# A change to a kernel

A Trainium2 kernel in Tile. Each change is traced through the code before it is run; then its result is given, and at the end why.

## The inputs

The reference program's inputs, by name, type and shape:

~~~text
x: float32 [64, 32, 256]
ctx_512: float32 [64, 257, 64]
L0_xattn_Wq: float32 [256, 256]
L0_xattn_Wkv_expand: float32 [512, 64]
L0_xattn_Wout: float32 [256, 256]
L0_attn_g_norm: float32 [256]
L0_attn_Wq: float32 [256, 2048]
L0_attn_Wkv: float32 [256, 256]
L0_attn_Wout: float32 [2048, 256]
L0_attn_g_out: float32 [256]
L0_ffn_Wr: float32 [16, 256]
L0_ffn_br: float32 [16]
L0_ffn_W1: float32 [1024, 256]
L0_ffn_W2: float32 [256, 1024]
L1_xattn_Wq: float32 [2048, 256]
L1_xattn_w_kc_q: float32 [16, 128, 192]
L1_xattn_w_kc_kv: float32 [16, 128, 64]
L1_xattn_W_qr: float32 [16, 192, 64]
L1_xattn_W_kr: float32 [16, 64, 64]
L1_xattn_Wo: float32 [256, 2048]
L1_attn_Wq: float32 [16, 256, 16]
L1_attn_bq: float32 [16, 16]
L1_attn_Wk: float32 [4, 256, 16]
L1_attn_bk: float32 [4, 16]
L1_attn_Wv: float32 [4, 256, 16]
L1_attn_bv: float32 [4, 16]
L1_ffn_router_w: float32 [256, 8]
L1_ffn_gate_w: float32 [8, 256, 512]
L1_ffn_up_w: float32 [8, 256, 512]
L1_ffn_down_w: float32 [8, 512, 256]
~~~

## The kernel

This version passes the check below. Parts that the changes do not touch are left out, as marked.

~~~python
from contextlib import ExitStack
import concourse.bass as bass
import concourse.tile as tile
from concourse import mybir
from concourse._compat import with_exitstack
F32 = mybir.dt.float32
AF = mybir.ActivationFunctionType
ALU = mybir.AluOpType
AX = mybir.AxisListType
PSUM = bass.MemoryType.PSUM
P = 128
B, S, D = 64, 32, 256
NT = B * S // P
NG = NT // 4
KC = D // P
NKV, DC = 257, 64
NH = 16
# ... lines 18 to 20 left out
DP = D + 4
# ... lines 22 to 27 left out
V_GOUT, V_BR, V_BV, V_GN, V_BQ, V_BK = 0, 256, 272, 336, 338, 340
V_N = 342
def bc(ap, axis, n):
    shape = list(ap.shape)
    shape.insert(axis, n)
    return ap.unsqueeze(axis).to_broadcast(shape)
@with_exitstack
def perceiver_kernel(ctx: ExitStack, tc: tile.TileContext, a: dict, out: bass.AP):
    nc = tc.nc
    const = ctx.enter_context(tc.tile_pool(name="const", bufs=1))
    xtp = ctx.enter_context(tc.tile_pool(name="xtp", bufs=2))
    xnp = ctx.enter_context(tc.tile_pool(name="xnp", bufs=4))
# ... lines 40 to 49 left out
        return pool.tile(shape, F32, name=name)
    def sm(name, shape):
        return small.tile(shape, F32, tag=name.split("_")[0], name=name)
    cst = const.tile([P, C_N], F32, name="cst")
    xf = [const.tile([P, DP], F32, tag=f"x{t}", name=f"x{t}") for t in range(NT)]
    xs = [x[:, :D] for x in xf]
# ... lines 56 to 67 left out
    for o in range(KC):
        nc.sync.dma_start(
            a_kv[0:DC, o * P : (o + 1) * P].rearrange("p (r z) -> p r z", r=4),
# ... lines 71 to 74 left out
    def load_ctxa(g):
        src_ = a["ctxa"].rearrange("d (t c) -> d t c", c=P)[:, 4 * g : 4 * g + 4, :]
        nc.sync.dma_start(ctxa[0:DC, 4 * g : 4 * g + 4, :], src_)
        nc.sync.dma_start(ctxa[DC:P, 4 * g : 4 * g + 4, 0:64], src_[:, :, 64:P])
# ... lines 79 to 81 left out
    vec = const.tile([P, V_N], F32, name="vec")
    nc.sync.dma_start(vec, a["vecs"])
    for t in range(4, NT):
        nc.sync.dma_start(xs[t], a["x"][t * P : (t + 1) * P, :])
    for g in range(1, NG):
# ... lines 87 to 91 left out
    m4 = cst[:, C_M4 : C_M4 + 4]
    caus = cst[:, C_CAUS : C_CAUS + S]
    desc = cst[:, C_DESC : C_DESC + 16]
    pad = const.tile([P, DP], F32, name="pad")
    nc.vector.memset(pad, 0.0)
    nc.vector.memset(pad[:, D : D + 1], 2.0 * B * S)
    srt = dram.tile([NR, DP], F32, name="srt")
# ... lines 99 to 106 left out
    def rstd_of(mv, n, name, power=False):
        if power:
            rs = sm(f"lnr_{name}", [P, n])
            nc.gpsimd.tensor_scalar(rs, mv[:, :, 1], EPS, None, ALU.add)
            nc.gpsimd.tensor_tensor(rs, rs, mhalf[:, 0:n], ALU.pow)
            return rs
        ve = sm(f"lnv_{name}", [P, n])
        nc.vector.tensor_scalar_add(ve, mv[:, :, 1], EPS)
        sd = sm(f"lns_{name}", [P, n])
        nc.scalar.activation(sd, ve, AF.Sqrt)
        rs = sm(f"lnr_{name}", [P, n])
        nc.vector.reciprocal(rs, sd)
        return rs
    def stats(mv_slot, src, name):
# ... lines 121 to 159 stand in the diff
            tp = ps.tile([P, 512], F32, tag="mm", name=f"tp_{name}{g}_{k}")
            for i in range(4):
                nc.tensor.transpose(
                    tp[:, i * P : (i + 1) * P], xn[i][:, k * P : (k + 1) * P], ident
                )
            if gain is None:
                nc.scalar.copy(xT[:, k, :], tp)
            else:
                nc.scalar.activation(xT[:, k, :], tp, AF.Copy, scale=gain[:, k : k + 1])
        return xT
    def transposed_part(xn, xT, ps, k, name):
        tp = ps.tile([P, 512], F32, tag="mm", name=f"tp_{name}_{k}")
        for i in range(4):
            nc.tensor.transpose(tp[:, i * P : (i + 1) * P], xn[i][:, k * P : (k + 1) * P], ident)
        nc.scalar.copy(xT[:, k, :], tp)
    def softmax_rows(s_ps, t, work, name):
        s = work.tile([P, NH, S], F32, tag="s", name=f"s_{name}{t}")
        nc.vector.scalar_tensor_tensor(
            s.rearrange("p (r h) k -> p r (h k)", r=4),
            s_ps[:, :, :P],
            0.25,
            bc(caus4, 1, 4),
            ALU.mult,
            ALU.add,
        )
# ... lines 185 to 196 stand in the diff
        for c in range(4):
            nc.tensor.transpose(pt[:, c * P : (c + 1) * P], sf[:, c * P : (c + 1) * P], ident)
        pT = work.tile([P, 4, P], F32, tag="pT", name=f"pT_{name}{t}")
        nc.scalar.copy(pT.rearrange("p c q -> p (c q)"), pt)
        return pT
    mask2 = const.tile([P, 2], F32, name="mask2")
    nc.vector.tensor_reduce(
        mask2, m8.rearrange("p (r w) -> p w r", r=4), AX.X, ALU.add
    )
    caus4 = const.tile([P, P], F32, name="caus4")
    nc.vector.tensor_copy(caus4.rearrange("p (h k) -> p h k", h=4), bc(caus, 1, 4))
    def by_pairs(dst, src_):
        for k in range(KC):
            for o in range(KC):
                nc.sync.dma_start(
# ... lines 212 to 219 stand in the diff
                    rs = slice(32 * r, 32 * r + 32)
# ... lines 221 to 227 stand in the diff
                    )
        return s_ps
    gn = vec[:, V_GN : V_GN + KC]
    latT = {}
    keys = {}
    mbw = ExitStack()
    mbp = mbw.enter_context(tc.tile_pool(name="mbp", bufs=8))
    wb0 = ExitStack()
    kvp = wb0.enter_context(tc.tile_pool(name="wB0", bufs=2))
    def keys_norm(g):
        latT[g] = ln_group(g, "b", twice=True, act=True, power=g == 0)
    def keys_turn(g, ps):
        latT[g] = transposed(latT[g], ps, g, "b", gain=gn)
    def keys_of(g, ps, part):
        xT = latT[g]
        if part == 0:
            keys[g] = kvp.tile([P, 4, D], F32, tag="kv", name=f"kvb{g}"), sm(f"ssk_b{g}", [P, 4])
        kv, ssk = keys[g]
        for i in range(2 * part, 2 * part + 2):
            kv_ps = ps.tile([P, D], F32, tag="mm", name=f"kvp{g}_{i}")
# ... lines 248 to 255 left out
            nc.scalar.copy(kv[:, i, :], kv_ps)
            junk = kvp.tile([P, P], F32, tag="junk", name=f"junkb{g}_{i}")
            nc.scalar.activation(junk, kv[:, i, :P], AF.Square, accum_out=ssk[:, i : i + 1])
        if part == 1:
            sk = sm(f"sk_b{g}", [P, 4])
            nc.scalar.activation(sk, ssk, AF.Sqrt, bias=keps, scale=1.0 / 16.0)
            rk = sm(f"rk_b{g}", [P, 4])
            nc.vector.reciprocal(rk, sk)
# ... lines 264 to 266 left out
    def turn_keys(g, ps):
        kv = keys[g]
        kT_ps = ps.tile([P, 512], F32, tag="mm", name=f"kTp{g}")
        for i in range(4):
            nc.tensor.transpose(kT_ps[:, i * P : (i + 1) * P], kv[:, i, :P], ident)
        kT = kvp.tile([P, 512], F32, tag="kT", name=f"kTb{g}")
        nc.vector.tensor_copy(kT, kT_ps)
        keys[g] = kT, kv
    with tc.tile_pool(name="wA", bufs=2) as work, tc.tile_pool(
# ... lines 276 to 282 stand in the diff
        nc.sync.dma_start(b_kv, a["b_wkv"].rearrange("(k p) o -> p k o", p=P))
        b_o = weight(wabp, "b_o", [P, NH, D])
        nc.sync.dma_start(b_o, a["b_wo"].rearrange("(h p) o -> p h o", p=P))
        c_1 = weight(wcp, "c_1", [P, KC, 1024])
        nc.sync.dma_start(c_1, a["c_w1T"].rearrange("(k p) o -> p k o", p=P))
# ... lines 288 to 291 left out
        feats, sc, vals, turned, ctxo = {}, {}, {}, {}, {}
        def group(g, part):
            if g >= NG:
                return
            if g not in feats:
                qT = work.tile([P, KC, 512], F32, tag="qT", name=f"qTa{g}")
# ... lines 298 to 304 stand in the diff
                if part == 1:
                    q_ps = ps2.tile([P, 512], F32, tag="mm", name=f"qa{g}_{o}")
                    for k in range(KC):
                        nc.tensor.matmul(
                            q_ps, a_q[:, k, osl], xT[:, k, :], start=(k == 0), stop=(k == KC - 1)
                        )
                    nc.scalar.copy(qT[:, o, :], q_ps)
                if part == 2:
                    k_ps = ps2.tile([P, 512], F32, tag="mm", name=f"ka{g}_{o}")
                    nc.tensor.matmul(
                        k_ps,
                        a_kv[0:DC, osl],
                        ctxa[0:DC, 4 * g : 4 * g + 4, :],
# ... lines 318 to 320 left out
                    for w in range(2):
                        nc.scalar.activation(
                            kd[:, o, :, w, :],
                            k_ps.rearrange("p (b k) -> p b k", b=16),
                            AF.Copy,
                            scale=mask2[:, w : w + 1],
                        )
# ... lines 328 to 336 stand in the diff
            v_ps = [ps2.tile([P, 512], F32, tag="mm", name=f"va{t}_{z}") for z in range(2)]
            for jj in range(2):
                for z in range(2):
                    zs = slice(64 * z, 64 * z + 64)
                    for r in range(4):
                        nc.tensor.matmul(
                            v_ps[z][32 * r : 32 * r + 32, jj * D : (jj + 1) * D],
                            ctxa[zs, t, jj * S : (jj + 1) * S],
                            a_kv[zs, D : 2 * D],
                            start=True,
                            stop=True,
                            tile_position=(64 * z, 32 * r),
                        )
            for z in range(2):
                for jj in range(2):
                    nc.vector.tensor_tensor(
                        vd[:, 2 * z + jj],
                        v_ps[z][:, jj * D : (jj + 1) * D].rearrange(
                            "p (c h d) -> p c h d", c=4, h=4
                        ),
                        bc(bc(m4, 2, 16), 1, 4),
                        ALU.mult,
                    )
        def gather(t):
            pT, vd = turned.pop(t), vals.pop(t)
            o_ps = ps1.tile([P, KC, P], F32, tag="o", name=f"oa{t}")
            for j in range(4):
                for c in range(4):
                    p0 = 64 * (c % 2)
                    nc.tensor.matmul(
                        o_ps[p0 : p0 + 64, c // 2, j * S : (j + 1) * S],
                        vd[:, j, c].rearrange("p h d -> p (h d)"),
                        pT[:, c, j * S : (j + 1) * S],
                        start=True,
                        stop=True,
                    )
            oT = ctxo[t] = work.tile([P, KC, P], F32, tag="oT", name=f"oTa{t}")
            nc.scalar.copy(oT, o_ps)
        def project(t):
            oT = ctxo.pop(t)
            y_ps = ps1.tile([P, D], F32, tag="o", name=f"ya{t}")
            for k in range(KC):
                nc.tensor.matmul(
                    y_ps, oT[:, k, :], a_o[:, k, :], start=(k == 0), stop=(k == KC - 1)
                )
            nc.vector.tensor_add(xs[t], xs[t], y_ps)
# ... lines 383 to 392 stand in the diff
            12: [lambda: keys_of(0, ps2, 0)],
            13: [lambda: keys_of(0, ps2, 1)],
            15: [lambda: turn_keys(0, ps2)],
        }
        for t in range(NT + 2):
            if t + 1 < NT:
                score(t + 1)
            if t > 1:
                project(t - 2)
# ... lines 402 to 411 stand in the diff
    maskd = [dram.tile([16, 512], F32, name=f"maskd{g}") for g in range(NG)]
    choice = {}
    def choose_norm(g, act=True):
        choice[g] = ln_group(g, "r", act=act)
    def choose_turn(g, ps, work):
        xn = choice[g]
        xT = choice[g] = work.tile([P, KC, 512], F32, tag="xTr", name=f"xTr{g}", bufs=1)
        for k in range(KC):
            tp = ps.tile([P, 512], F32, tag="mm", name=f"tpr{g}_{k}")
            for i in range(4):
                nc.tensor.transpose(
                    tp[:, i * P : (i + 1) * P], xn[i][:, k * P : (k + 1) * P], ident
                )
            nc.scalar.copy(xT[:, k, :], tp)
        return xT
    def choose_blocks(g, ps, work):
        xT = choice[g]
        lg = work.tile([P, 4, 16], F32, tag="lg", name=f"lgc{g}", bufs=1)
        l_ps = ps.tile([P, 4, 16], F32, tag="mm", name=f"lpc{g}")
# ... lines 431 to 439 left out
        nc.vector.tensor_tensor(lg, l_ps, bc(vec[:, V_BR : V_BR + 16], 1, 4), ALU.add)
        mx = sm(f"mxc_{g}", [P, 4])
        nc.vector.tensor_reduce(mx, lg, AX.X, ALU.max)
        nc.vector.tensor_tensor(lg, lg, bc(mx, 2, 16), ALU.subtract)
        nc.scalar.activation(lg, lg, AF.Exp)
        su = sm(f"suc_{g}", [P, 4])
        nc.vector.tensor_reduce(su, lg, AX.X, ALU.add)
        ri = sm(f"ric_{g}", [P, 4])
        nc.vector.reciprocal(ri, su)
        nc.vector.tensor_tensor(lg, lg, bc(ri, 2, 16), ALU.mult)
        mask = work.tile([P, 4, 16], F32, tag="mask", name=f"maskc{g}", bufs=1)
        choice[g] = lg, mx, mask
    def choose_best(g, work, rounds):
        lg, mx, mask = choice[g]
        for r in rounds:
            nc.vector.tensor_reduce(mx, lg, AX.X, ALU.max)
            eq = work.tile([P, 4, 16], F32, tag="eq", name=f"eqc{g}_{r}", bufs=1)
            nc.vector.tensor_tensor(eq, lg, bc(mx, 2, 16), ALU.is_equal)
            nc.vector.tensor_tensor(eq, eq, bc(desc, 1, 4), ALU.mult)
            m2 = sm(f"m2c_{g}_{r}", [P, 4])
            nc.vector.tensor_reduce(m2, eq, AX.X, ALU.max)
# ... lines 461 to 470 left out
        mT_ps = ps.tile([16, 512], F32, tag="mm", name=f"mTp{g}")
# ... lines 472 to 476 left out
    def spread_to(mb, g, f):
        src = maskd[g].rearrange("(f z) t -> z f t", z=2)
# ... lines 479 to 524 left out
    def fetch(t, work):
        ct = work.tile([P, 2, NKV], F32, tag="rct", name=f"rct{t}", bufs=1)
        rt = work.tile([P, 2, NKV], F32, tag="rrt", name=f"rrt{t}", bufs=1)
        for z in range(2):
            src = a["ctxT"][:, 4 * t + 2 * z : 4 * t + 2 * z + 2, :]
# ... lines 530 to 553 left out
    with tc.tile_pool(name="wB", bufs=2) as work, tc.tile_pool(
        name="psB", bufs=1, space=PSUM
    ) as ps1, tc.tile_pool(name="psB2", bufs=2, space=PSUM) as ps2, tc.manual_schedule(
        engines={
# ... lines 558 to 562 left out
    ):
# ... lines 564 to 585 left out
        def query_part(n_):
# ... lines 587 to 590 left out
                queries[pair] = work.tile([P, NH, 256], F32, tag="qT", name=f"qTb{pair}")
            qT = queries[pair]
            xT = latT[pair // 2]
            c0 = 256 * (pair % 2)
            q_ps = ps2.tile([P, 2, 256], F32, tag="mm", name=f"qb{pair}_{h2}")
# ... lines 596 to 616 left out
        def similar(t):
            g, i = divmod(t, 4)
            kT = keys[g][0]
            qT, q2 = queries[t // 2], squares.pop(t)
            s_ps = ps1.tile([P, 512], F32, tag="S", name=f"Sb{t}")
# ... lines 622 to 642 left out
        def scale(t):
            s_ps, rq = sims[t]
            nc.vector.reciprocal(rq, rq)
            pT = sims[t] = work.tile([P, 512], F32, tag="pT", name=f"pTb{t}")
            nc.vector.tensor_tensor(pT, s_ps, rq, ALU.mult)
        def power(t):
            nc.scalar.activation(sims[t], sims[t], AF.Exp)
        def share(t):
            pT = sims[t]
            den = ps1.tile([P, 512], F32, tag="W", name=f"denb{t}", bufs=4)
            nc.tensor.matmul(den, blk, pT, start=True, stop=True)
            rd = work.tile([P, 512], F32, tag="rq", name=f"rdb{t}")
            nc.vector.reciprocal(rd, den)
            nc.vector.tensor_tensor(pT, pT, rd, ALU.mult)
        def gather(t):
            g, i = divmod(t, 4)
            kv, pT = keys[g][1], sims.pop(t)
            oT = ctxo[t] = work.tile([P, NH, P], F32, tag="oT", name=f"oTb{t}", bufs=1)
            av = [ps1.tile([P, 512], F32, tag="W", name=f"avb{t}_{j}", bufs=4) for j in range(4)]
            for j in range(4):
                jsl = slice(j * S, (j + 1) * S)
                nc.tensor.matmul(av[j], kv[jsl, i, P:], pT[jsl, :], start=True, stop=True)
            for j in range(4):
                jsl = slice(j * S, (j + 1) * S)
                avr = av[j].rearrange("p (h q) -> p h q", h=NH)
                if j % 2 == 0:
                    nc.vector.tensor_copy(oT[:, :, jsl], avr)
                else:
                    nc.scalar.copy(oT[:, :, jsl], avr)
# ... lines 672 to 678 left out
        def norm_stats(t):
            mv = sm(f"lnm_bo{t}", [P, 1, 2])
            stats(mv[:, 0, :], outs[t], f"bo{t}")
            ve = sm(f"lnv_bo{t}", [P, 1])
# ... lines 683 to 686 left out
        def norm_out(t):
            y_ps, mv, sd = outs.pop(t)
            rs = sm(f"lnr_bo{t}", [P, 1])
# ... lines 690 to 697 left out
        for n_ in range(AHEAD):
# ... lines 699 to 701 left out
        steps = {}
# ... lines 703 to 731 left out
        def spread(g):
            mb = []
            for f in range(8):
                mb.append(mbp.tile([P, 512], F32, tag="mb", name=f"mb{g}_{f}"))
# ... lines 736 to 795 left out
    with tc.tile_pool(name="wC", bufs=2) as work, tc.tile_pool(
        name="psC", bufs=2, space=PSUM
    ) as ps2, tc.manual_schedule(
        engines={mybir.EngineType.PE, mybir.EngineType.Activation}
    ):
# ... lines 801 to 920 left out
        xT = xT_c1
        rot0 = d_context(
            0, w1.tile([P, 4, NKV], F32, name="ct_d0"), w1.tile([P, 4, 2, DC], F32, name="na_d0")
        )
        for g in range(1, NG):
            hs = []
            for f in range(8):
                hs.append(work.tile([P, 512], F32, tag="h", name=f"hc{g}_{f}", bufs=9))
                hidden(g, f, xT, mb[f], hs[f], ps2, "h")()
            if g == 1:
                mb = spread(2)
                xn = ln_group(2, "c", power=True)
# ... lines 933 to 935 left out
            if g == 3:
                xn = ln_group(0, "d", power=True)
# ... lines 938 to 943 left out
            for i in range(4):
                output(g, hs, i, ps2, "y")
                if (g, i) == (1, 1):
                    xT = transposed(xn, ps2, 2, "c")
# ... lines 948 to 952 left out
                if g == 3 and i == 0:
                    latT[0] = transposed(xn, ps2, 0, "d")
# ... lines 955 to 964 left out
    with mbw, wd1:
# ... lines 966 to 968 left out
        with tc.tile_pool(name="wD", bufs=2) as work, tc.tile_pool(
            name="psD", bufs=1, space=PSUM
        ) as ps1, tc.tile_pool(
            name="psD2", bufs=2, space=PSUM
        ) as ps2, tc.manual_schedule(engines={mybir.EngineType.PE}):
# ... lines 974 to 987 stand in the diff
                        q_ps,
                        (e_q if part == 1 else e_k)[:, k, o * P : (o + 1) * P],
                        xT[:, k, :],
                        start=(k == 0),
                        stop=(k == KC - 1),
                    )
                if part == 1:
                    nc.scalar.activation(
                        qT[:, o, :], q_ps, AF.Identity, bias=e_b[:, 0, o : o + 1]
                    )
                else:
                    for w in range(2):
                        nc.scalar.activation(
                            kd[:, o, :, w, :],
                            q_ps.rearrange("p (b k) -> p b k", b=16),
                            AF.Identity,
                            scale=mask2[:, w : w + 1],
                            bias=e_bk[:, o, w : w + 1],
# ... lines 1006 to 1017 left out
            nc.vector.tensor_reduce(of4, ident.rearrange("p (z k) -> p z k", k=4), AX.X, ALU.add)
            nc.vector.tensor_reduce(
                maskj, of4.rearrange("p (r j) -> p j r", r=4)[:, 0:4], AX.X, ALU.add
# ... lines 1021 to 1025 left out
            def last_part(t, o_ps):
                for r in range(4):
                    rs = slice(32 * r, 32 * r + 32)
                    nc.tensor.matmul(
                        o_ps[rs, 1, 0:S],
                        plast[t % 3][rs, :],
                        ident[rs, rs],
# ... lines 1033 to 1049 left out
                    queries[gh] = work.tile([P, 8, 8, S], F32, tag="qT", name=f"qTd{gh}")
                d_queries(gh, r2, ps1, "mm")
            def score(b):
                ct = rot[b // 4][0]
                qT = queries[b // 8]
                probs[b] = pb = work.tile([P, 2, 2, NKV], F32, tag="pp", name=f"pp{b}", bufs=3)
                for u in range(2):
                    s_ps = ps2.tile([P, 2, 512], F32, tag="S", name=f"Sd{b}_{u}")
# ... lines 1058 to 1070 left out
                    for hh in range(2):
                        nc.scalar.activation(
# ... lines 1073 to 1075 left out
                            bias=nm[:, hh : hh + 1],
# ... lines 1077 to 1088 left out
            def turn(b):
                pT = work.tile([P, 2, 512], F32, tag="pT", name=f"pTd{b}")
                for c in range(2):
# ... lines 1092 to 1101 left out
                    else:
                        nc.vector.tensor_copy(pT[:, c, :], pt)
                o_ps = ps1.tile([P, 2, 256], F32, tag="o", name=f"od{b}")
                if b % 4 == 0 and b > 0:
                    last_part(b // 4 - 1, o_ps)
                del probs[b]
                probsT[b] = pT, o_ps
            def gather(b):
                t, j = divmod(b, 4)
                if j == 0:
                    ctxo[t] = work.tile([P, 8, P], F32, tag="co", name=f"co{t}")
                na, (pT, o_ps) = rot[t][1], probsT.pop(b)
                for c in range(2):
                    for hh in range(2):
                        nc.tensor.matmul(
                            o_ps[64 * hh : 64 * hh + 64, 0, :],
                            na[:, j, c, :],
                            pT[:, c, hh * 256 : (hh + 1) * 256],
                            start=(c == 0),
                            stop=(c == 1),
                        )
                nc.vector.tensor_copy(
                    ctxo[t][:, :, j * S : (j + 1) * S],
                    o_ps[:, 0, :].rearrange("p (r q) -> p r q", r=8),
                )
            def project(t):
                co = ctxo.pop(t)
                y_ps = ps1.tile([P, D], F32, tag="mm", name=f"yd{t}")
# ... lines 1130 to 1133 left out
                nc.tensor.matmul(
                    y_ps,
                    lastT.pop(t).rearrange("p j q -> p (j q)"),
# ... lines 1137 to 1140 left out
                nc.vector.tensor_add(xs[t], xs[t], y_ps)
# ... lines 1142 to 1145 left out
            steps, lat = {}, {}
            for g in range(1, NG):
                b0 = 16 * (g - 1)
                steps[b0 + 1] = lambda g=g: lat.update({g: ln_group(g, "d", power=g == 3)})
                def half(k, g=g):
                    if k == 0:
                        latT[g] = xtp.tile([P, KC, 512], F32, tag="xT", name=f"xT_d{g}")
                    transposed_part(lat[g], latT[g], ps1, k, f"d{g}")
# ... lines 1154 to 1162 stand in the diff
                    else e_features(0, z // KC, z % KC, ps1)
                )
            for b in range(NB + 2):
                if b % 4 == 1 and b // 4 + 2 < NT:
                    rotated(b // 4 + 2)
# ... lines 1168 to 1173 left out
                if 1 <= b <= NB:
                    gather(b - 1)
                if b % 4 == 3 or b == NB - 2:
                    r0 = b // 4 * NE * P if b % 4 == 3 else NE * B * S
                    nc.sync.dma_start(
                        srt[r0 : r0 + NE * P].rearrange("(j p) c -> p j c", p=P), bc(pad, 1, NE)
                    )
                if b in steps:
                    steps[b]()
# ... lines 1183 to 1188 left out
                elif b == NB:
                    last_part(NT - 1, ps1.tile([P, 2, 256], F32, tag="o", name="odl"))
                if b == 40:
                    nc.gpsimd.tensor_tensor(e_bk, bc(e_b[:, 1], 2, 2), bc(mask2, 1, KC), ALU.mult)
                if b == 16:
# ... lines 1194 to 1196 left out
                    for k in range(KC):
                        for z in range(4):
                            o, w = divmod(z, 2)
# ... lines 1200 to 1208 left out
                    for z, v0 in enumerate((V_BQ, V_BK)):
# ... lines 1210 to 1217 left out
                    e_v = wep.tile([P, KC, DC], F32, name="e_v")
# ... lines 1219 to 1223 left out
    for e in range(NE):
        for n_, (key, k_) in enumerate((("f_wg", KC), ("f_wu", KC), ("f_wd", 4))):
            nc.sync.dma_start(
                fw[:, e * FE + n_ * 1024 : e * FE + n_ * 1024 + 1024].rearrange(
# ... lines 1228 to 1248 left out
    cum = w1.tile([P, NT + 1, NE], F32, name="cum")
    nc.vector.memset(cum[:, 0, :], 0.0)
    slots = w1.tile([P, NT], mybir.dt.uint32, name="slots")
    for t in range(NT):
        nc.gpsimd.tensor_copy(xf[t][:, D : D + 1], token[:, t : t + 1])
# ... lines 1254 to 1263 stand in the diff
            if part == 0:
                e_group_start(g)
                for k in range(KC):
                    transposed_part(lat.pop(g) if k else lat[g], feats[g][2], ps2, k, f"e{g}")
# ... lines 1268 to 1343 stand in the diff
            for k in range(KC):
                tp = ps2.tile([P, 512], F32, tag="mm", name=f"tpf{ts[0]}_{k}")
                for i in range(len(ts)):
                    nc.tensor.transpose(
                        tp[:, i * P : (i + 1) * P], xn[i][:, k * P : (k + 1) * P], ident
                    )
                nc.scalar.copy(xT[:, k, : len(ts) * P], tp[:, : len(ts) * P])
        def route(ts):
            n_, t0 = len(ts), ts[0]
            xT = rows.pop(ts)
            l_ps = ps2.tile([P, n_, NE], F32, tag="mm", name=f"lpf{t0}")
            for i in range(n_):
# ... lines 1356 to 1363 left out
            rt = sm(f"rtf_{t0}", [P, n_, NE])
            nc.scalar.activation(rt, l_ps, AF.Exp, scale=-1.0)
            nc.vector.tensor_scalar_add(rt, rt, 1.0)
            nc.vector.reciprocal(rt, rt)
            mx = sm(f"mxf_{t0}", [P, n_])
            nc.vector.tensor_reduce(mx, rt, AX.X, ALU.max)
            nc.vector.tensor_tensor(rt, rt, bc(mx, 2, NE), ALU.is_equal)
            nc.vector.tensor_tensor(rt, rt, bc(desc[:, 0:NE], 1, n_), ALU.mult)
            m2 = sm(f"m2f_{t0}", [P, n_])
            nc.vector.tensor_reduce(m2, rt, AX.X, ALU.max)
            nc.vector.tensor_tensor(
                oh[:, t0 : t0 + n_, :], rt, bc(m2, 2, NE), ALU.is_equal
            )
            for i, t in enumerate(ts):
                nc.vector.tensor_add(cum[:, t + 1, :], cum[:, t, :], oh[:, t, :])
                nc.gpsimd.tensor_copy(xf[t][:, D + 1 : D + 2], mx[:, i : i + 1])
        def send(ts):
            n_ = len(ts)
            gs = slice(ts[0], ts[0] + n_)
            rank = ps2.tile([P, n_ * NE], F32, tag="mm", name=f"rank{ts[0]}")
# ... lines 1384 to 1389 left out
            sl = sm(f"slr_{ts[0]}", [P, n_, NE])
            nc.vector.tensor_tensor(
                sl, rank.rearrange("p (t e) -> p t e", e=NE), bc(base, 1, n_), ALU.add
            )
            nc.vector.tensor_tensor(sl, sl, oh[:, gs, :], ALU.mult)
            slf = sm(f"slf_{ts[0]}", [P, n_])
            nc.vector.tensor_reduce(slf, sl, AX.X, ALU.add)
            nc.vector.tensor_copy(slots[:, gs], slf)
            for t in ts:
                d = nc.gpsimd.indirect_dma_start(
                    out=srt,
                    out_offset=bass.IndirectOffsetOnAxis(ap=slots[:, t : t + 1], axis=0),
                    in_=xf[t],
                    in_offset=None,
                ).ins
                for e in sent:
                    tc.declare_no_dep(d, e.name, reason="rows of different tokens")
                sent.append(d)
        def count():
            cnt = ps2.tile([P, NE], F32, tag="mm", name="cnt")
            nc.tensor.matmul(cnt, one, cum[:, NT, :], start=True, stop=True)
            n_t = w1.tile([P, NE, NT], F32, name="n_t")
            nc.vector.tensor_tensor(n_t, bc(cnt, 2, NT), bc(n128, 1, NE), ALU.is_gt)
            tiles = w1.tile([P, NE], F32, name="tiles")
            nc.vector.tensor_reduce(tiles, n_t, AX.X, ALU.add)
            nc.vector.tensor_scalar_mul(tiles, tiles, float(P))
            last = w1.tile([P, NE], F32, name="last")
            nc.vector.tensor_tensor_scan(last, one[:, 0:NE], tiles, 0.0, ALU.mult, ALU.add)
            L = NE - 1
            te = w1.tile([P, NS, L], F32, name="te")
            nc.vector.tensor_tensor(te, bc(ntile, 2, L), bc(last[:, 0:L], 1, NS), ALU.is_ge)
            tef = w1.tile([P, NS], F32, name="tef")
            nc.vector.tensor_reduce(tef, te, AX.X, ALU.add)
            nc.vector.tensor_tensor(te, te, bc(tiles[:, 0:L], 1, NS), ALU.mult)
            row = w1.tile([P, NS], F32, name="row")
            nc.vector.tensor_reduce(row, te, AX.X, ALU.add)
            nc.vector.tensor_sub(row, ntile, row)
            nc.vector.scalar_tensor_tensor(row, tef, float(B * S), row, ALU.mult, ALU.add)
# ... lines 1428 to 1434 left out
        for g in range(3):
            for z, step in enumerate((route_norm, route_turn, route, send)):
                routing[4 * g + 5 + z] = [(step, tuple(range(4 * g, 4 * g + 4)))]
        most, rest = (12, 13, 14), (15,)
        routing[15].append((route_norm, most))
        routing[16] += [(route_turn, most), (route_norm, rest)]
# ... lines 1441 to 1461 stand in the diff
    we0.close()
    with tc.tile_pool(name="wF", bufs=2) as work:
        landed = mybir.DependencyInfo(mybir.DependencyClass.Sync, mybir.DependencyReason.DATA)
        with tc.tile_pool(name="psF", bufs=2, space=PSUM) as ps2, tc.manual_schedule(
            engines={mybir.EngineType.PE}
        ):
            def fetch_rows(j):
                r = work.tile([P, DP], F32, tag="r", name=f"r{j}", bufs=4)
                row = nc.sync.value_load(rowi[0:1, j : j + 1], min_val=0, max_val=NR - P)
                ld = nc.sync.dma_start(r, srt[bass.ds(row, P), :]).ins
                for d in sent:
                    tc.add_manual_dep(ld, d.name, landed, reason="rows of any token")
                xn = work.tile([P, D], F32, tag="xn", name=f"xns{j}")
                nc.vector.tensor_scalar(
                    xn, r[:, :D], r[:, D + 2 : D + 3], r[:, D + 3 : D + 4], ALU.mult, ALU.add
# ... lines 1477 to 1480 left out
                for k in range(KC):
                    nc.tensor.transpose(tp[:, k, :], xn[:, k * P : (k + 1) * P], ident)
                xT = work.tile([P, KC, P], F32, tag="xTs", name=f"xTs{j}")
                nc.scalar.copy(xT, tp)
# ... lines 1485 to 1527 left out
            for j in range(NS + 1):
# ... lines 1529 to 1543 left out
                if j > 0:
                    r, ti, _ = rows_of.pop(j - 1)
# ... lines 1546 to 1630 left out
~~~

## The check

Each version is built for the chip and then run in the instruction-level simulator with its race detector on. The run must end, and the outputs must be finite and agree with the reference within bounds. A version can fail by a data race, a semaphore race, a deadlock, NaN or inf, wrong values, a read of memory that it has not written, or a refusal by the build. The simulator fills memory that was never written with NaN and refuses most reads of bytes that still belong to an earlier tile. Tile gives a tile its slot at its first write; tiles of one tag take their slots in the order in which the code first writes them, while other ready work may be reordered; a deadlock over slots is found when the kernel is built. The race detector takes semaphore waits and drains, with what follows from them, as order. Queue order serves between TensorE's matmuls and transposes, except in the row-tile case below; on another engine it does not order a compute instruction's write after an earlier compute instruction's read, whatever the distance. It also counts as data races, when nothing orders them, two engines on one PSUM bank and 32-partition quadrant, reads included; two matmuls from different row tiles of one tiling mode into one bank and quadrant; and two Pool instructions in which different Q7 cores both read or both write the same 16 partitions, the cores being counted from each operand's start partition. A wait on an engine's compute instruction covers its earlier compute instructions. Most reads of SBUF or PSUM bytes last written under another tensor's name are refused, padding included.

## Change 1, to the kernel above

~~~diff
--- before.py
+++ after.py
@@ -121,39 +121,40 @@
         st = sm(f"lnb_{name}", [P, 6])
         nc.vector.bn_stats(st, src)
         nc.vector.bn_aggr(mv_slot, st)
+    def ln_scale(mv, name, twice=False, power=False):
+        rs = rstd_of(mv, 4, name, power)
+        if twice:
+            v2 = sm(f"lnw_{name}", [P, 4, 2])
+            nc.vector.tensor_tensor(v2[:, :, 1], mv[:, :, 1], rs, ALU.mult)
+            nc.vector.tensor_tensor(v2[:, :, 1], v2[:, :, 1], rs, ALU.mult)
+            rs2 = rstd_of(v2, 4, f"{name}b", power)
+            nc.vector.tensor_tensor(rs2, rs2, rs, ALU.mult)
+            rs = rs2
+        sh = sm(f"lnh_{name}", [P, 4])
+        nc.vector.scalar_tensor_tensor(sh, mv[:, :, 0], -1.0, rs, ALU.mult, ALU.mult)
+        return rs, sh
+    def ln_out(x_, rs, sh, i, name, act=False):
+        y = xnp.tile([P, D], F32, tag="xn", name=f"xn_{name}_{i}")
+        if act:
+            nc.scalar.activation(
+                y, x_, AF.Identity, scale=rs[:, i : i + 1], bias=sh[:, i : i + 1]
+            )
+        else:
+            nc.vector.scalar_tensor_tensor(
+                y,
+                x_,
+                rs[:, i : i + 1],
+                sh[:, i : i + 1].to_broadcast([P, D]),
+                ALU.mult,
+                ALU.add,
+            )
+        return y
     def ln_group(g, name, twice=False, act=False, power=False):
         mv = sm(f"lnm_{name}{g}", [P, 4, 2])
         for i in range(4):
             stats(mv[:, i, :], xs[4 * g + i], f"{name}{g}_{i}")
-        rs = rstd_of(mv, 4, f"{name}{g}", power)
-        if twice:
-            v2 = sm(f"lnw_{name}{g}", [P, 4, 2])
-            nc.vector.tensor_tensor(v2[:, :, 1], mv[:, :, 1], rs, ALU.mult)
-            nc.vector.tensor_tensor(v2[:, :, 1], v2[:, :, 1], rs, ALU.mult)
-            rs2 = rstd_of(v2, 4, f"{name}{g}b", power)
-            nc.vector.tensor_tensor(rs2, rs2, rs, ALU.mult)
-            rs = rs2
-        sh = sm(f"lnh_{name}{g}", [P, 4])
-        nc.vector.scalar_tensor_tensor(sh, mv[:, :, 0], -1.0, rs, ALU.mult, ALU.mult)
-        xn = []
-        for i in range(4):
-            y = xnp.tile([P, D], F32, tag="xn", name=f"xn_{name}{g}_{i}")
-            x_ = xs[4 * g + i]
-            if act:
-                nc.scalar.activation(
-                    y, x_, AF.Identity, scale=rs[:, i : i + 1], bias=sh[:, i : i + 1]
-                )
-            else:
-                nc.vector.scalar_tensor_tensor(
-                    y,
-                    x_,
-                    rs[:, i : i + 1],
-                    sh[:, i : i + 1].to_broadcast([P, D]),
-                    ALU.mult,
-                    ALU.add,
-                )
-            xn.append(y)
-        return xn
+        rs, sh = ln_scale(mv, f"{name}{g}", twice, power)
+        return [ln_out(xs[4 * g + i], rs, sh, i, f"{name}{g}", act) for i in range(4)]
     def transposed(xn, ps, g, name, gain=None):
         xT = xtp.tile([P, KC, 512], F32, tag="xT", name=f"xT_{name}{g}")
         for k in range(KC):
@@ -185,12 +186,7 @@
         mx = sm(f"mx_{name}{t}", [P, NH])
         nc.vector.tensor_reduce(mx, s, AX.X, ALU.max)
         nc.gpsimd.tensor_tensor(s, s, bc(mx, 2, S), ALU.subtract)
-        nc.scalar.activation(s, s, AF.Exp)
-        su = sm(f"su_{name}{t}", [P, NH])
-        nc.vector.tensor_reduce(su, s, AX.X, ALU.add)
-        ri = sm(f"ri_{name}{t}", [P, NH])
-        nc.vector.reciprocal(ri, su)
-        return s, ri
+        return s
     def heads_on_partitions(s, ps, t, work, name):
         pt = ps.tile([P, 512], F32, tag="PT", name=f"ptp_{name}{t}")
         sf = s.rearrange("p h k -> p (h k)")
@@ -212,8 +208,7 @@
                     dst[:, k, o * P : (o + 1) * P].rearrange("p (r z) -> p r z", r=4),
                     src_[k * P : (k + 1) * P, :].rearrange("p (r o z) -> p o r z", r=4, o=2)[:, o],
                 )
-    def scores(ps, qT, kd, i, name):
-        s_ps = ps.tile([P, 4, 512], F32, tag="S", name=f"S_{name}")
+    def scores(s_ps, qT, kd, i):
         for o in range(KC):
             for j in range(4):
                 for r in range(4):
@@ -221,7 +216,7 @@
                     nc.tensor.matmul(
                         s_ps[j * S : (j + 1) * S, r, o * 64 : (o + 1) * 64],
                         qT[rs, o, i * P + j * S : i * P + (j + 1) * S],
-                        kd[rs, o, 4 * i + j].rearrange("p w k -> p (w k)"),
+                        kd[rs, o % kd.shape[1], 4 * i + j].rearrange("p w k -> p (w k)"),
                         start=True,
                         stop=True,
                         tile_position=(32 * r, 32 * j),
@@ -276,7 +271,14 @@
         name="psA", bufs=1, space=PSUM
     ) as ps1, tc.tile_pool(
         name="psA2", bufs=2, space=PSUM
-    ) as ps2, tc.manual_schedule(engines={mybir.EngineType.PE}):
+    ) as ps2, tc.manual_schedule(
+        engines={
+            mybir.EngineType.PE,
+            mybir.EngineType.DVE,
+            mybir.EngineType.Activation,
+            mybir.EngineType.Pool,
+        }
+    ):
         b_q = weight(wabp, "b_q", [P, KC, 2048])
         nc.sync.dma_start(b_q, a["b_wq"].rearrange("(k p) o -> p k o", p=P))
         b_kv = const.tile([P, KC, D], F32, name="b_kv")
@@ -298,7 +300,9 @@
                 kd = work.tile([P, KC, 16, 2, S], F32, tag="kd", name=f"kda{g}")
                 feats[g] = [qT, kd, None]
             if part == 0:
-                feats[g][2] = transposed(ln_group(g, "a", power=True), ps2, g, "a")
+                feats[g][2] = transposed(lat.pop(g), ps2, g, "a")
+            if part == 3 and g + 1 < NG:
+                lat[g + 1] = ln_group(g + 1, "a", power=True)
             qT, kd, xT = feats[g]
             for o in range(KC):
                 osl = slice(o * P, (o + 1) * P)
@@ -328,9 +332,17 @@
         def score(t):
             g, i = divmod(t, 4)
             qT, kd, _ = feats[g]
-            s_ps = scores(ps1, qT, kd, i, f"a{t}")
+            s_ps = ps1.tile([P, 4, 512], F32, tag="S", name=f"S_a{t}")
+            scores(s_ps, qT, kd, i)
             sc[t] = softmax_rows(s_ps, t, work, "a")
-            s, ri = sc[t]
+        def power(t):
+            nc.scalar.activation(sc[t], sc[t], AF.Exp)
+        def share(t):
+            s = sc[t]
+            su = sm(f"su_a{t}", [P, NH])
+            nc.vector.tensor_reduce(su, s, AX.X, ALU.add)
+            ri = sm(f"ri_a{t}", [P, NH])
+            nc.vector.reciprocal(ri, su)
             nc.gpsimd.tensor_tensor(s, s, bc(ri, 2, S), ALU.mult)
         def values(t):
             vd = vals[t] = work.tile([P, 4, 4, 4, NH], F32, tag="vd", name=f"vda{t}", bufs=3)
@@ -383,10 +395,14 @@
         warm = ps2.tile([P, 256], F32, tag="mm", name="warm")
         for _ in range(18):
             nc.tensor.matmul(warm, pad[:, 0:P], pad[:, 0:256], start=True, stop=True)
+        lat = {0: ln_group(0, "a", power=True)}
         for part in (0, 1, 2):
             group(0, part)
         score(0)
         values(0)
+        power(0)
+        lat[1] = ln_group(1, "a", power=True)
+        share(0)
         first = {
             9: [lambda: keys_norm(0)],
             11: [lambda: keys_turn(0, ps2)],
@@ -402,10 +418,14 @@
             if t + 1 < NT:
                 values(t + 1)
             if t < NT:
-                turned[t] = heads_on_partitions(sc.pop(t)[0], ps1, t, work, "a")
+                turned[t] = heads_on_partitions(sc.pop(t), ps1, t, work, "a")
+            if t + 1 < NT:
+                power(t + 1)
             if 1 <= t <= NT:
                 gather(t - 1)
             group(t // 4 + 1, t % 4)
+            if t + 1 < NT:
+                share(t + 1)
             for step in first.get(t, ()):
                 step()
     wa.close()
@@ -974,14 +994,30 @@
             we0 = ExitStack()
             e_w = we0.enter_context(tc.tile_pool(name="wE0", bufs=2, side="right"))
             feats = {}
+            vd = [
+                e_w.tile([P, 4, 4, 4, NH + 1], F32, name=f"vde{z}", bufs=1) for z in range(3)
+            ]
+            def e_values():
+                for vd_ in vd:
+                    nc.gpsimd.memset(vd_, 0.0)
+                    nc.gpsimd.tensor_copy(
+                        vd_.rearrange("p j c h d -> p (j c) h d")[:, :, :, NH], bc(m4, 1, 16)
+                    )
+            def e_bias(g):
+                for t in range(4 * g, 4 * g + 4):
+                    x4 = xs[t].rearrange("p (c h d) -> p c h d", c=4, h=4)
+                    bv = vec[:, V_BV : V_BV + DC].rearrange("p (c d) -> p c d", c=4)
+                    nc.gpsimd.tensor_tensor(x4, x4, bc(bv, 2, 4), ALU.add)
             def e_group_start(g):
                 feats[g] = (
                     e_w.tile([P, KC, 512], F32, tag="qT", name=f"qTe{g}"),
-                    e_w.tile([P, KC, 16, 2, S], F32, tag="kd", name=f"kde{g}"),
+                    e_w.tile([P, 1, 16, 2, S], F32, tag="kd", name=f"kde{g}"),
                     xtp.tile([P, KC, 512], F32, tag="xT", name=f"xT_e{g}"),
                 )
             def e_features(g, part, o, ps):
                 qT, kd, xT = feats[g]
+                if part == 2 and o > 0:
+                    return
                 q_ps = ps.tile([P, 512], F32, tag="mm", name=f"qe{g}_{o}_{part}")
                 for k in range(KC):
                     nc.tensor.matmul(
@@ -1154,9 +1190,12 @@
                 steps[b0 + 3] = lambda half=half: half(0)
                 steps[b0 + 7] = lambda half=half: half(1)
             steps[48] = lambda: lat.update(e=ln_group(0, "e", power=True))
+            steps[49] = lambda: e_bias(0)
+            steps[53] = e_values
             steps[50] = lambda: e_group_start(0)
             steps[61] = lambda: lat.update(e1=ln_group(1, "e", power=True))
-            for z, b_ in enumerate((51, 55, 56, 58, 59, 60)):
+            steps[62] = lambda: e_bias(1)
+            for z, b_ in enumerate((51, 55, 56, 58, 59)):
                 steps[b_] = lambda z=z: (
                     transposed_part(lat["e"], feats[0][2], ps1, z, "e0")
                     if z < KC
@@ -1254,10 +1293,15 @@
     with tc.tile_pool(name="wE", bufs=2) as work, tc.tile_pool(
         name="psE", bufs=1, space=PSUM
     ) as ps1, tc.tile_pool(name="psE2", bufs=2, space=PSUM) as ps2, tc.manual_schedule(
-        engines={mybir.EngineType.PE}
+        engines={
+            mybir.EngineType.PE,
+            mybir.EngineType.DVE,
+            mybir.EngineType.Activation,
+        }
     ):
-        sc, vals, turned = {}, {}, {}
+        sc, turned, mvs = {}, {}, {}
         lat[1] = lat["e1"]
+        s_all = ps1.tile([P, 4, 512], F32, name="S_e")
         def group(g, part):
             if g >= NG:
                 return
@@ -1268,76 +1312,94 @@
             if part in (1, 2):
                 for o in range(KC):
                     e_features(g, part, o, ps2)
-            if part == 3 and g + 1 < NG:
-                lat[g + 1] = ln_group(g + 1, "e", power=True)
+        def norm(g, part):
+            if g >= NG:
+                return
+            if part == 0:
+                mvs[g] = sm(f"lnm_e{g}", [P, 4, 2])
+            if part < 2:
+                for i in (2 * part, 2 * part + 1):
+                    stats(mvs[g][:, i, :], xs[4 * g + i], f"e{g}_{i}")
+            if part == 1:
+                mvs[g] = ln_scale(mvs[g], f"e{g}", power=True)
+            if part == 2:
+                lat[g] = [ln_out(xs[4 * g + i], *mvs[g], i, f"e{g}") for i in range(4)]
+            if part == 3:
+                e_bias(g)
         def score(t):
             g, i = divmod(t, 4)
             qT, kd, xT = feats[g]
-            s_ps = scores(ps1, qT, kd, i, f"e{t}")
-            sc[t] = softmax_rows(s_ps, t, work, "e")
-            v_ps = ps2.tile([P, 4, DC], F32, tag="mm", name=f"ve{t}")
+            scores(s_all, qT, kd, i)
+            sc[t] = softmax_rows(s_all, t, work, "e")
+        def power(t):
+            nc.scalar.activation(sc[t], sc[t], AF.Exp)
+        def values(t):
+            g, i = divmod(t, 4)
+            v_ps = s_all[:, t % 2, P : P + 4 * DC].rearrange("p (j d) -> p j d", j=4)
             for j in range(4):
                 for k in range(KC):
                     for r in range(4):
                         nc.tensor.matmul(
                             v_ps[32 * r : 32 * r + 32, j, :],
-                            xT[:, k, i * P + j * S : i * P + (j + 1) * S],
+                            feats[g][2][:, k, i * P + j * S : i * P + (j + 1) * S],
                             e_v[:, k, :],
                             start=(k == 0),
                             stop=(k == KC - 1),
                         )
-            vb = work.tile([P, 4, DC], F32, tag="vb", name=f"vbe{t}", bufs=1)
-            nc.vector.tensor_tensor(vb, v_ps, bc(vec[:, V_BV : V_BV + DC], 1, 4), ALU.add)
-            vd = vals[t] = work.tile([P, 4, 4, 4, NH], F32, tag="vd", name=f"vde{t}", bufs=3)
-            for j in range(4):
-                nc.gpsimd.tensor_tensor(
-                    vd[:, j],
-                    bc(vb[:, j, :].rearrange("p (g d) -> p g d", g=4), 2, 4),
-                    bc(bc(m4, 2, 16), 1, 4),
-                    ALU.mult,
-                )
+            return v_ps
+        def place_values(t, v_ps):
+            for r in range(4):
+                rs = slice(32 * r, 32 * r + 32)
+                dst = vd[t % 3][rs].rearrange("p j c h d -> p (j c) h d")[:, :, r, :NH]
+                src = v_ps[rs].rearrange("p j (c d) -> p (j c) d", c=4)
+                if r == 0:
+                    nc.vector.tensor_copy(dst, src)
+                else:
+                    nc.scalar.copy(dst, src)
         def gather(t):
-            pT, vd, ri = turned.pop(t), vals.pop(t), sc.pop(t)[1]
-            o_ps = ps1.tile([P, D], F32, tag="o", name=f"oe{t}")
+            pT = turned.pop(t)
+            o_ps = ps1.tile([P, NH, NH + 1], F32, tag="o", name=f"oe{t}")
             for c in range(4):
                 for j in range(4):
                     nc.tensor.matmul(
-                        o_ps[j * S : (j + 1) * S, c * 64 : (c + 1) * 64],
+                        o_ps[j * S : (j + 1) * S, 4 * c : 4 * c + 4, :],
                         pT[:, c, j * S : (j + 1) * S],
-                        vd[:, j, c].rearrange("p h d -> p (h d)"),
+                        vd[t % 3][:, j, c].rearrange("p h d -> p (h d)"),
                         start=True,
                         stop=True,
                     )
+            ri = sm(f"ri_e{t}", [P, NH])
+            nc.vector.reciprocal(ri, o_ps[:, :, NH])
             on = work.tile([P, D], F32, tag="on", name=f"one{t}", bufs=1)
             nc.vector.tensor_tensor(
-                on.rearrange("p (h d) -> p h d", h=NH),
-                o_ps.rearrange("p (h d) -> p h d", h=NH),
-                bc(ri, 2, 16),
-                ALU.mult,
+                on.rearrange("p (h d) -> p h d", h=NH), o_ps[:, :, :NH], bc(ri, 2, 16), ALU.mult
             )
             nc.gpsimd.tensor_tensor(xs[t], xs[t], on, ALU.add)
         rows = {}
         sent = []
         def route_stats(t):
-            rows[t] = sm(f"lnm_f{t}", [P, 1, 2])
-            stats(rows[t][:, 0, :], xs[t], f"f{t}")
+            g, i = divmod(t, 4)
+            if i == 0:
+                rows[g] = sm(f"lnf_{g}", [P, 4, 2])
+            stats(rows[g][:, i, :], xs[t], f"f{t}")
         def route_norm(ts):
+            g, i0 = divmod(ts[0], 4)
             n_ = len(ts)
-            mv = sm(f"lnq_f{ts[0]}", [P, n_, 2])
-            for i, t in enumerate(ts):
-                nc.gpsimd.tensor_copy(mv[:, i, :], rows[t][:, 0, :])
+            mv = rows[g][:, i0 : i0 + n_, :]
+            sc2 = sm(f"lnq_f{ts[0]}", [P, 4, 2])
             rs = rstd_of(mv, n_, f"f{ts[0]}", True)
-            sh = sm(f"lnh_f{ts[0]}", [P, n_])
-            nc.vector.scalar_tensor_tensor(sh, mv[:, :, 0], -1.0, rs, ALU.mult, ALU.mult)
+            nc.vector.tensor_copy(sc2[:, :n_, 0], rs)
+            nc.vector.scalar_tensor_tensor(
+                sc2[:, :n_, 1], mv[:, :, 0], -1.0, rs, ALU.mult, ALU.mult
+            )
             rows[ts] = []
             for i, t in enumerate(ts):
                 y = xnp.tile([P, D], F32, tag="xn", name=f"xn_f{t}")
                 nc.scalar.activation(
-                    y, xs[t], AF.Identity, scale=rs[:, i : i + 1], bias=sh[:, i : i + 1]
+                    y, xs[t], AF.Identity, scale=sc2[:, i, 0:1], bias=sc2[:, i, 1:2]
                 )
                 rows[ts].append(y)
-                nc.gpsimd.tensor_copy(xf[t][:, D + 2 : D + 3], rs[:, i : i + 1])
-                nc.gpsimd.tensor_copy(xf[t][:, D + 3 : DP], sh[:, i : i + 1])
+                nc.gpsimd.tensor_copy(xf[t][:, D + 2 : DP], sc2[:, i, :])
         def route_turn(ts):
             xn = rows[ts]
             xT = rows[ts] = work.tile([P, KC, 512], F32, tag="xTf", name=f"xTf{ts[0]}", bufs=1)
@@ -1441,21 +1503,33 @@
         routing[17] = [
             (route, most), (route_turn, rest), (send, most), (route, rest), (send, rest)
         ]
+        v_ps = {}
         score(0)
+        v_ps[0] = values(0)
+        power(0)
         group(1, 0)
         group(1, 1)
+        place_values(0, v_ps.pop(0))
         for t in range(NT + 1):
             if t + 1 < NT:
                 score(t + 1)
+            if t > 0:
+                gather(t - 1)
+            if t + 1 < NT:
+                v_ps[t + 1] = values(t + 1)
             if t < NT:
-                turned[t] = heads_on_partitions(sc[t][0], ps1, t, work, "e")
+                turned[t] = heads_on_partitions(sc.pop(t), ps1, t, work, "e")
+            if t + 1 < NT:
+                power(t + 1)
             if t > 1:
                 group(t // 4 + 1, t % 4)
-            if t > 0:
-                gather(t - 1)
-                route_stats(t - 1)
+            norm(t // 4 + 2, t % 4)
             for step, ts in routing.get(t, ()):
                 step(ts)
+            if t + 1 < NT:
+                place_values(t + 1, v_ps.pop(t + 1))
+            if t > 0:
+                route_stats(t - 1)
         for step, ts in routing[NT + 1]:
             step(ts)
         rowi, tei = count()
~~~

### Trace

1. The diff in order.
   - `ln_group` is split into `ln_scale` and `ln_out`, with the same tags.
   - `softmax_rows` now stops after the subtraction.
   - `scores` takes its PSUM tile and indexes `kd` by `o % kd.shape[1]`.
   - Phase A puts four engines in manual order, adds `power` and `share`, and moves the norms earlier through `lat`.
   - Phase D allocates three `vde` tiles in `e_w`, adds `e_values` and `e_bias`, narrows `kd` to one block, and drops step 60.
   - Phase E puts DVE and Activation in manual order and uses one `s_all` of 4 banks for scores and values. It takes the denominator from a 17th column and splits the norms in `norm`. It packs the routing statistics in `rows[g]` under tag `lnf` and moves `route_stats` to the end of the iteration.

2. `ln_scale` and `ln_out`. The names become `f"{name}{g}"` and then `f"{name}b"`, so the tags are unchanged. `ln_out` takes `xs[4 * g + i]` and columns `i` of `rs` and `sh`. The arithmetic is the old arithmetic; nothing moves in the first call.

3. Phase A order. Could the four `xn` slots form a cycle under manual order? `lat[0]` is consumed by `group(0, 0)` before `lat[1]` is written. `lat[1]` is consumed by `group(1, 0)` at t=0. `lat[2]` comes at t=3 and is consumed at t=4; `lat[3]` comes at t=7 and is consumed at t=8. `keys_norm(0)` follows at t=9. Each set is read in code before the next set's first write, so no cycle arises here. For t=0, `power(0)` precedes `share(0)`, and both precede `heads_on_partitions`. In the loop, `power(t+1)` and `share(t+1)` precede the next trip's transposes. Closed by that code order.

4. Narrow `kd`. Steps 51, 55, 56, 58, 59 give z=0..4: two transposes, then `e_features` (1,0), (1,1), (2,0). The dropped z=5 was (2,1), which now returns early. `scores` reads `kd[rs, o % 1, ...]`, which is block 0, and z=4 writes it. Whether the key weights repeat over `o` rests on left-out lines; the head layout `(r h)` with key group r is consistent with it.

5. `vde` and the denominator. One tile is 4·4·4·17 floats. `memset` writes all of it, then column 16 becomes `m4`, shape [P,16,4] on both sides. `place_values` fills partitions 32r, head r, columns 0:16 from `v_ps` with (j c) = 16 rows and d = 16. So row p contributes only to head p//32, as `m4` did. `o_ps` is 16·17·4 = 1088 bytes, within one bank, and each matmul writes 68 columns from a 68-column rhs. Column 16 is then the sum of exponentials, and `reciprocal` reads it after the matmuls. All sound.

6. The value bias. The weights are normalised after the gather, so adding bv to xs once equals adding it to the values. `e_bias(0)` runs at step 49 after the norm at 48, `e_bias(1)` at 62 after 61, and `norm` uses part 3 after part 2. For group 2 the bias comes at t=3, before `gather(8)` at t=9. The norm therefore never sees the bias. Closed.

7. `s_all` banks. Scores write bank r, columns 0:128, from row tile r only, so no two row tiles share a bank. `values` writes bank t%2, columns 128:384, with a full 128-row operand. Could a `start=True` clear an open sum? Per the Trainium skill's PSUM page it clears the bits of the whole bank and quadrant. For each j, k=0 runs over all r, then k=1; the next j starts after that, and no score is pending accumulation. Data stay. DVE reads of one bank against PE writes are accesses to one tile, which Tile serializes. The total is 4 for `s_all`, 1 for `PT`, 1 for `o`, 2 for `mm`: 8 banks.

8. `xn` slots in E. At t=5 `route_norm` writes four `xn_f`; at t=6 `norm(3, 2)` needs four slots before `route_turn` in code. DVE waits for the PE transposes of `route_turn`. Does that PE work need a later DVE instruction? `route_turn` needs `xn_f` (Activation, t=5), `mm` slots freed by Activation's reads of `group(2, 1)` and `group(2, 2)`, and PE work of t=6 fed by earlier DVE work. None follows the blocked `ln_out` on DVE, so the wait ends.

9. Moved statistics. `route_stats(t - 1)` is now the last statement of trip t, after `for step, ts in routing.get(t, ()): step(ts)`.
   - First: `routing[5]` runs `route_norm((0,1,2,3))`. `route_stats(3)` ran at the end of t=4. All four rows exist.
   - Middle: `routing[9]` and `routing[13]` likewise need stats 7 and 11, done at the end of t=8 and t=12.
   - Last: `routing[15].append((route_norm, most))` with `most = (12, 13, 14)`. `route_stats(14)` is at the end of t=15, after this step. `routing[16]` runs `route_norm` for `(15,)`, while `route_stats(15)` is at the end of t=16, again after it.
   In the old loop `route_stats(t - 1)` stood ahead of the routing steps, so both were ready.

10. What the late calls read. `divmod(12, 4)` gives g=3, i0=0, and `mv = rows[3][:, 0:3, :]`. `rows[3]` was allocated by `route_stats(12)` at t=13; columns 0 and 1 were written at t=13 and t=14. Column i=2 has no writer before `rstd_of` reads `mv[:, :, 1]`. Tile draws dependencies from trace order, so the later `bn_aggr` into column 2 is ordered after the read rather than before it. At t=16 column 3 is read in the same way.

11. What lies there. The old `route_norm` read four live `lnm` tiles, so the `small` pool gives a tag at least four slots. Tag `lnf` has only `lnf_0` to `lnf_3` in the printed lines, so `lnf_3` takes a slot no tile used. Its column 2 is memory never written, which the simulator fills with NaN. That value would go through `pow` into `sc2` and the row sent to `srt`.

12. Forecast. Steps 2 to 8 close. The read of `rows[3]` at t=15 is certain on every schedule, since the write is traced after the read. The failure should be a read of unwritten memory; NaN on the way is the other face of the same fault and is ranked second.

Verdict before the run: it reads memory that it has not written, or goes out of bounds (chance of passing: 4 in 100).

### Result

The version read memory that it had not written, or went out of bounds.

~~~text
RuntimeError: Attempt to read data for sbuf tensor lnf_3_11174 (id: 1639) accessed memory that's partially uninitialized
~~~

## Trying a fix

Steps 9 to 11 found it: `lnf_3` in the message is `rows[3]`, read by `route_norm` at t=15 before `route_stats(14)` fills column 2. The repair puts `route_stats(t - 1)` ahead of the routing loop, which also cures t=16; the packed tile stays.

~~~diff
--- before.py
+++ after.py
@@ -1525,10 +1525,10 @@
                 group(t // 4 + 1, t % 4)
             norm(t // 4 + 2, t % 4)
+            if t > 0:
+                route_stats(t - 1)
             for step, ts in routing.get(t, ()):
                 step(ts)
             if t + 1 < NT:
                 place_values(t + 1, v_ps.pop(t + 1))
-            if t > 0:
-                route_stats(t - 1)
         for step, ts in routing[NT + 1]:
             step(ts)
~~~

Columns 2 and 3 of `lnf_3` are now written in code before their readers at t=15 and t=16. On DVE the statistics wait for the Pool addition of `gather(t - 1)`, which needs only earlier DVE work; `route_turn` at t=6 and t=10 does not need them, so no slot cycle is added. The tail of E and what follows it were hidden by the stop; a second fault there is the main remaining risk. Chance of passing: 84 in 100.

The patched version passed the check.

The pass confirms that the late `route_stats` calls were the only fault the check met; the patched version was not run on a chip. The patch cures the fault and keeps the packed statistics. It gives up the late place of `route_stats` on every trip, though t=15 and t=16 alone need the early one. Moving the routing loop to the end of the trip would be another place to mend; no run tested it.

## Why change 1 failed

Tile orders conflicting accesses as they are traced, so in a loop unrolled at compile time, like this one, a write traced after a read cannot feed it; steps 9 and 10 and the passing run bear this out. Before the change, `route_stats(t - 1)` stood ahead of the routing steps. A chip would be harmed too: the 128 rows of tile 14, and those of tile 15 at t=16, would be normalised with leftover bytes (not run).

The trace in hindsight. Steps 9 and 10 decided it and hold. Step 11's "at least four slots" does not follow: the old `route_norm` read the `lnm` tiles in four separate Pool copies, and Pool was not in manual order, so the four tiles need not have been live at once. The pool's line is left out; the message confirms that some of the bytes were unwritten. Step 4 on the narrow `kd` rested on left-out weight lines; the patched version keeps that code and passes in the simulator. Step 8's slot question is likewise answered by that pass for the build.

To carry over. When a producer call is moved behind a table of scheduled steps in the same loop trip, check each table entry, the irregular last ones above all, for a step that consumes that trip's product.
